# A change to a kernel

A Trainium2 kernel in raw Bass. Each change is traced through the code before it is run; then its result is given, and at the end why.

## The inputs

From the reference program:

~~~python
kernel_name = 'mk_vit_tower_d1_tok_img1024_r4_acc035'
~~~

The reference program's inputs, by name, type and shape:

~~~text
x: float32 [64, 3, 96, 96]
L0_tok_W1: float32 [768, 256]
L0_tok_b1: float32 [256]
L0_tok_W2: float32 [256, 256]
L0_tok_b2: float32 [256]
L0_attn_q_w: float32 [256, 256]
L0_attn_q_b: float32 [256]
L0_attn_k_w: float32 [256, 256]
L0_attn_k_b: float32 [256]
L0_attn_v_w: float32 [256, 256]
L0_attn_v_b: float32 [256]
L0_attn_o_w: float32 [256, 256]
L0_attn_o_b: float32 [256]
L0_ffn_task_ids: int32 [4]
L0_ffn_gw1: float32 [256, 512]
L0_ffn_gb1: float32 [512]
L0_ffn_gw2: float32 [512, 8]
L0_ffn_gb2: float32 [8]
L0_ffn_We1: float32 [8, 256, 512]
L0_ffn_be1: float32 [8, 512]
L0_ffn_We2: float32 [8, 512, 256]
L0_ffn_be2: float32 [8, 256]
L0_ffn_Ws1: float32 [256, 512]
L0_ffn_bs1: float32 [512]
L0_ffn_Ws2: float32 [512, 256]
L0_ffn_bs2: float32 [256]
~~~

## The kernel

This version passes the check below. Parts that the changes do not touch are left out, as marked.

~~~python
import concourse.bass as bass
from concourse import mybir
from contextlib import ExitStack
F32 = mybir.dt.float32
BF16 = mybir.dt.bfloat16
I32 = mybir.dt.int32
U32 = mybir.dt.uint32
ALU = mybir.AluOpType
ACT = mybir.ActivationFunctionType
AX = mybir.AxisListType
ds = bass.ds
P = 128
IMAGES, SEQ = 64, 36
D = 256
CD = D // P
KP = 768 // P
H, DH = 16, 16
HC = H // CD
HID = 512
CH = HID // P
E = 8
T = IMAGES * SEQ
NG = 3 * SEQ
GROUPS = -(-IMAGES // 3)
NL = T - (GROUPS - 1) * NG
ROW = D + 2
REGION = T + P
DUMMY = E * REGION
TILES = 2 * T // P + E - 1
EPS = 1e-5
QUART = 4
C_ID = 0
C_MASK = C_ID + P
C_HEAD = C_MASK + NG
C_TRI = C_HEAD + HC
C_IOTA = C_TRI + P
C_BASE = C_IOTA + E
C_LT = C_BASE + E
C_J = C_LT + E * E
C_TOK = C_J + TILES * E
C_PADT = C_TOK + GROUPS
C_VALID = C_PADT + 1
C_N = C_VALID + 1
CHOOSE = 4
ROUTE = 17
VGAP = P - DH
class Group:
    def __init__(self, turns, turn, r, count):
        self.turns, self.turn, self.r = turns, turn, r
        self.g = turn * turns + r
        self.par = r % 2
        known = isinstance(self.g, int)
        self.exists = not known or 0 <= self.g < count
        self.n = NL if known and self.g == GROUPS - 1 else NG
    def is_number(self, g):
        return isinstance(self.g, int) and self.g == g
    def use(self, slots):
        return self.turn * (self.turns // slots) + self.r // slots + 1
def wait(engine, semaphore, value):
    if isinstance(value, int) and value <= 0:
        return
    engine.wait_ge(semaphore, value)
def wait_alone(engine, semaphore, value):
    if isinstance(value, int) and value <= 0:
        return
    engine.wait_ge(semaphore, value)
    if not isinstance(value, int):
        engine.nop(nofuse=True)
def pipeline(engine, step, depth, count=GROUPS, turns=2):
    start = -(-(depth + 2) // turns) * turns
    stop = (count - 1) // turns * turns
    def run(turn, u):
        step(lambda s: Group(turns, turn + (u - s) // turns, (u - s) % turns, count))
    for t in range(start):
        run(t // turns, t % turns)
    with engine.Fori(start // turns, stop // turns) as turn:
        for u in range(turns):
            run(turn, u)
    for t in range(stop, count + depth):
        run(t // turns, t % turns)
def spread(ap, shape):
    return ap.unsqueeze(1).broadcast_to(shape)
def spread_in(ap, shape):
    return ap.unsqueeze(2).broadcast_to(shape)
def vit_kernel(nc, a):
    ctx = ExitStack()
    with ctx:
        def sb(name, shape, dt=F32):
            return ctx.enter_context(nc.sbuf_tensor(name, shape, dt))
        def sem(name):
            return ctx.enter_context(nc.semaphore(name))
        const = sb("const", [P, C_N])
# ... lines 93 to 109 left out
        gb1c, bs1c = cols[:, 3 * CD:3 * CD + CH], cols[:, 3 * CD + CH:3 * CD + 2 * CH]
        gb2c = cols[0:E, 3 * CD + 2 * CH:]
        rows = sb("rows", [P, 4 * D])
        b2r, vbr, obr, bs2r = (rows[:, i * D:(i + 1) * D] for i in range(4))
        we1 = sb("we1", [P, E * CD * HID])
        resid = sb("resid", [P, GROUPS * D])
        routed = sb("routed", [P, GROUPS * D])
        xn2t_all = sb("xn2t_all", [P, CD, T])
        expo = sb("expo", [P, 1])
        warm = sb("warm", [P, 1])
        arena = sb("arena", [P, E * CH * D + E * HID + E * D])
        we2 = arena[:, 0:E * CH * D]
        be1r = arena[:, E * CH * D:E * CH * D + E * HID]
# ... lines 123 to 136 left out
        def pair(*shape):
            return [piece(*shape), piece(*shape)]
# ... lines 139 to 160 left out
        xn2 = sb("xn2", [P, D])
        gh = [wqk[:, i, 0:CH * NG].rearrange("p (c n) -> p c n", c=CH) for i in range(2)]
        logit_t = [sb(f"logit_t{i}", [E, NG]) for i in range(2)]
        at_ = [E * CH * D]
        def batch(*shape):
            n = GROUPS
            for d in shape:
                n *= d
            v = arena[:, at_[0]:at_[0] + n]
            at_[0] += n
            if len(shape) == 1:
                return v.rearrange("p (g e) -> p g e", g=GROUPS)
            return v.rearrange("p (g k e) -> p g k e", g=GROUPS, k=shape[0])
        logit, order = sb("logit", [P, E]), sb("order", [P, E])
        whose = sb("whose", [P, E], U32)
        top, chosen = batch(E), batch(E)
        before = [batch(E) for i in range(2)]
        place_of, num, den = batch(E), batch(E), batch(E)
        topf, hot, hot_place = batch(2), batch(2, E), batch(2, E)
        gsum = batch(1)
        assert at_[0] <= E * CH * D + E * HID
        slot_f = sb("slot_f", [P, GROUPS * 2])
        gates = sb("gates", [P, GROUPS, 2])
        count_all = sb("count_all", [P, E])
        slot_i = [sb(f"slot_i{i}", [P, 2], U32) for i in range(2)]
        sent = [[sb(f"sent{k}{i}", [P, ROW]) for i in range(2)] for k in range(2)]
        pad = sb("pad", [P, ROW])
        tf = tokw[0:1, 0:8 * E + 5 * TILES * E]
        counts, ntile, start_t, end_t = (tf[:, i * E:(i + 1) * E] for i in range(4))
        wt = tf[:, 4 * E:5 * E]
        tb = [tf[:, 8 * E + i * TILES * E:8 * E + (i + 1) * TILES * E].rearrange("p (j e) -> p j e", e=E)
              for i in range(5)]
# ... lines 193 to 195 left out
        lt_tmp = sb("lt_tmp", [1, E * E])
        left = [0]
        def late(*shape):
            n = shape[0] * (shape[1] if len(shape) > 1 else 1)
            v = routed[:, left[0]:left[0] + n]
            left[0] += n
            assert left[0] <= GROUPS * D
            return v if len(shape) == 1 else v.rearrange("p (c n) -> p c n", c=shape[0])
        xe = [late(ROW) for i in range(4)]
        xe_t = [late(CD, P) for i in range(2)]
        epre = late(HID)
        ehid = [late(HID) for i in range(2)]
        ehid_t = [late(CH, P) for i in range(2)]
        ey = late(D)
        eout = [late(D) for i in range(2)]
        etok = [sb(f"etok{i}", [P, 1], U32) for i in range(4)]
        egate = [sb(f"egate{i}", [P, 1]) for i in range(4)]
        bank = [ctx.enter_context(nc.psum_tensor(f"bank{i}", [P, 512], F32)) for i in range(8)]
        def view(b, c, n):
            return bank[b][:, 0:c * NG].rearrange("p (c n) -> p c n", n=NG)[:, :, 0:n]
        S = {name: sem(name) for name in """
            const_in w1_in w2_in wqk_in wv_in wo_in cols_in rows_in gw1_in gw2_in ws1_in ws2_in we1_in late_in
            patch0_in patch1_in prep_dve prep_steps v_zeroed pool_steps
            emb_done pre_done tanh_done silu_done tok_done ln1_stat ln1_rstd ln1_done base_done t1_done xnt_ready
            qk_done v_done q_ready k_ready km_ready v_ready score_done smax_done diff_done exp_done pt_done
            probt_ready pv_done rsum_done rt_done rt_ready attt_ready o_done x1_done ln2_stat ln2_rstd ln2_done
            t3_done xn2t_ready routed_ready
            gh_done gelu_done logit_done logit_out logitt_done choose route htanh_done rank_done
            scatter0 scatter1 sent_steps sent_ready totals_done table_steps tabled pad_set pads_in padacc_in
            sh_done shgelu_done so_done acc_ready acc_in
            xe0_in xe1_in xe2_in xe3_in xet_done xet_ready meta_done eh_done epre_done egelu_done eht_done eht_ready
            ey_done eyb_done eout_ready ey_steps added out_done
        """.split()}
        block = ctx.enter_context(nc.Block())
        @block.sync
        def _(sp):
            def load(dst, src, s, n=16):
                sp.dma_start(dst, src).then_inc(S[s], 16)
            load(w1, a["w1"], "w1_in")
            def load_patch(G):
                if not G.exists:
                    return
                wait(sp, S["emb_done"], G.g - 1)
                if G.n == NG:
                    src = a["patch"][ds(G.g * P, P), :]
                else:
                    src = a["patch_last"]
                dst = patch[G.par][:, :, 0:G.n]
                sp.dma_start(dst, src.rearrange("p (k n) -> p k n", k=KP)).then_inc(S[f"patch{G.par}_in"], 16)
            load_patch(Group(2, 0, 0, GROUPS))
            load(cols[:], a["cols"], "cols_in")
# ... lines 247 to 253 left out
            def step(at):
                G = at(0)
                if isinstance(G.g, int) and G.g < 2:
                    return
                load_patch(G)
# ... lines 259 to 263 left out
            load(we1[:], a["we1"], "we1_in")
            sp.wait_ge(S["pv_done"], GROUPS)
            sp.wait_ge(S["rt_done"], GROUPS)
            load(we2, a["we2"], "late_in")
            sp.wait_ge(S["pad_set"], 1)
            sp.dma_start(a["slots"][DUMMY:DUMMY + P, :], pad[:]).then_inc(S["pads_in"], 16)
            sp.dma_start(a["acc"][T:T + P, :], pad[:, 0:D]).then_inc(S["acc_in"], 16)
            sp.wait_ge(S["tabled"], 1)
            for e in range(E):
                c = sp.value_load(count_i[0:1, e:e + 1], min_val=0, max_val=T)
                sp.dma_start(a["slots"][ds(c + e * REGION, P), :], pad[:]).then_inc(S["pads_in"], 16)
            sp.wait_ge(S["tabled"], 1)
            sp.wait_ge(S["sent_ready"], 1)
            load(be1r, a["be1"].broadcast_to([P, E * HID]), "late_in")
            load(be2r, a["be2"].broadcast_to([P, E * D]), "late_in")
            sp.wait_ge(S["pads_in"], 16 * (E + 1))
            sp.wait_ge(S["scatter0"], 16 * 2 * (GROUPS // 2))
            sp.wait_ge(S["scatter1"], 16 * 2 * (GROUPS // 2))
            def tile_load(j, u):
                r = sp.value_load(table[0:1, ds(j, 1)], min_val=0, max_val=DUMMY)
                wait(sp, S["xet_done"], j - 3)
                wait(sp, S["meta_done"], j - 3)
                sp.dma_start(xe[u], a["slots"][ds(r, P), :]).then_inc(S[f"xe{u}_in"], 16)
            for j in range(4):
                tile_load(j, j)
# ... lines 289 to 291 left out
            for j in range(TILES // 4 * 4, TILES):
                tile_load(j, j % 4)
            sp.wait_ge(S["added"], 16 * TILES)
        @block.tensor
        def _(pe):
# ... lines 297 to 318 left out
            def norm1_t(G):
                n = G.n
                if G.is_number(0):
                    pe.wait_ge(S["const_in"], 16)
                pe.wait_ge(S["ln1_done"], G.g + 1)
                for c in range(CD):
                    last = nc.tensor.transpose(bank[4][:, c * NG:c * NG + n], xn[0:n, c * P:(c + 1) * P],
                                               ident[0:n, 0:n])
                last.then_inc(S["t1_done"], 1)
            def project_qk(b, first, n):
                for c in range(CD):
                    m = first + c
                    for k in range(CD):
                        last = mm(bank[b][:, c * NG:c * NG + n], wqk[:, k, m * P:(m + 1) * P], xn_t[:, k, 0:n],
                                  start=k == 0, stop=k == CD - 1)
                last.then_inc(S["qk_done"], 1)
            def qkv(new, mid):
                G = new
                n = G.n
                if G.is_number(0):
                    for s in "wqk_in wv_in".split():
                        pe.wait_ge(S[s], 16)
                pe.wait_ge(S["xnt_ready"], G.g + 1)
                wait(pe, S["k_ready"], G.g)
                wait(pe, S["xn2t_ready"], G.g - 1)
                project_qk(6, CD, n)
                if mid.exists:
                    sums_t(mid)
                for k in range(CD):
                    last = mm(bank[5][0:n, 0:D], xn_t[:, k, 0:n], wv[:, k, :], start=k == 0, stop=k == CD - 1)
                last.then_inc(S["v_done"], 1)
                wait(pe, S["probt_ready"], G.g * 4)
                project_qk(0, 0, n)
# ... lines 352 to 362 left out
            def probs_t(G, j):
                n = G.n
                pe.wait_ge(S["exp_done"], G.g * 4 + j + 1)
                for i in range(QUART):
                    last = nc.tensor.transpose(bank[j][0:n, i * NG:i * NG + n], prob[0:n, j * QUART + i, 0:n],
                                               ident[0:n, 0:n])
                last.then_inc(S["pt_done"], 1)
            def values(G, j):
                n = G.n
                pe.wait_ge(S["v_ready"], G.g + 1)
                wait(pe, S["attt_ready"], G.g)
                c = j * QUART // HC
                pe.wait_ge(S["probt_ready"], G.g * 4 + j + 1)
                for h in range(j * QUART, (j + 1) * QUART):
                    at = VGAP + h * P - DH * (h % HC)
                    last = mm(bank[7][:, c * NG:c * NG + n], v_wide[G.par][0:n, at:at + P], prob_t[0:n, h, 0:n],
                              start=h % HC == 0, stop=h % HC == HC - 1)
                if h == H - 1:
                    last.then_inc(S["pv_done"], 1)
# ... lines 382 to 402 left out
            def norm2_t(G):
                n = G.n
                pe.wait_ge(S["ln2_done"], G.g + 1)
                for c in range(CD):
                    last = nc.tensor.transpose(bank[6][:, c * NG:c * NG + n], xn2[0:n, c * P:(c + 1) * P],
                                               ident[0:n, 0:n])
                last.then_inc(S["t3_done"], 1)
            def step_a(at):
# ... lines 411 to 420 left out
                    probs_t(mid, 0)
                    probs_t(mid, 1)
                    probs_t(mid, 2)
                    values(mid, 0)
                    probs_t(mid, 3)
                    values(mid, 1)
                if new.exists:
                    norm1_t(new)
                if old.exists:
                    norm2_t(old)
                if mid.exists:
                    values(mid, 2)
                    values(mid, 3)
                if new.exists:
                    qkv(new, mid)
                elif mid.exists:
                    sums_t(mid)
            pipeline(pe, step_a, 2)
            def route_hidden(G):
                n = G.n
                wait(pe, S["gelu_done"], G.g - 1)
                for m in range(CH):
                    for k in range(CD):
                        last = mm(bank[G.par][:, m * NG:m * NG + n], gw1[:, k, m * P:(m + 1) * P],
                                  xn2t_all[:, k, ds(G.g * NG, n)], start=k == 0, stop=k == CD - 1)
                last.then_inc(S["gh_done"], 1)
            def route_logits(G):
                n = G.n
                pe.wait_ge(S["gelu_done"], G.g + 1)
                wait(pe, S["logit_out"], G.g - 1)
                for c in range(CH):
                    last = mm(bank[2 + G.par][0:E, 0:n], gw2[:, c, :], gh[G.par][:, c, 0:n], start=c == 0,
                              stop=c == CH - 1)
                last.then_inc(S["logit_done"], 1)
            def logits_t(G):
                n = G.n
                wait(pe, S["choose"], (G.g - 2) * CHOOSE + 1)
                wait_alone(pe, S["logit_out"], G.g + 1)
                nc.tensor.transpose(bank[4 + G.par][0:n, 0:E], logit_t[G.par][:, 0:n], ident[0:E, 0:E]).then_inc(
                    S["logitt_done"], 1)
            def step_b(at):
                new, mid, old = at(0), at(1), at(2)
                if new.exists:
                    route_hidden(new)
                if mid.exists:
                    route_logits(mid)
                if old.exists:
                    logits_t(old)
            pe.wait_ge(S["gw1_in"], 16)
            pe.wait_ge(S["gw2_in"], 16)
            pe.wait_ge(S["xn2t_ready"], GROUPS)
            pe.wait_ge(S["probt_ready"], 4 * GROUPS)
            pipeline(pe, step_b, 2)
            def rank():
                pe.wait_ge(S["route"], 11)
                ranks = bank[6][0:NG, 0:GROUPS * E]
                mm(ranks, tri[0:NG, 0:NG], chosen[0:NG].rearrange("p g e -> p (g e)"), start=True, stop=False)
                mm(ranks, ones[0:NG, 0:NG], before[1][0:NG].rearrange("p g e -> p (g e)"), start=False,
                   stop=True).then_inc(S["rank_done"], 1)
                mm(bank[7][0:1, 0:E], ones[0:NG, 0:1], count_all[0:NG, :], start=True, stop=True).then_inc(
                    S["totals_done"], 1)
            def shared_hidden(G):
                n = G.n
                wait(pe, S["shgelu_done"], G.g - 1)
                for m in range(CH):
                    for k in range(CD):
                        last = mm(bank[G.par][:, m * NG:m * NG + n], ws1[:, k, m * P:(m + 1) * P],
                                  xn2t_all[:, k, ds(G.g * NG, n)], start=k == 0, stop=k == CD - 1)
                last.then_inc(S["sh_done"], 1)
            def shared_out(G):
                n = G.n
                if G.is_number(0):
                    pe.wait_ge(S["choose"], CHOOSE * GROUPS)
                pe.wait_ge(S["shgelu_done"], G.g + 1)
                wait(pe, S["acc_ready"], G.g - 1)
# ... lines 496 to 499 left out
            def step_c(at):
                if at(0).exists:
                    shared_hidden(at(0))
                if at(1).exists:
                    shared_out(at(1))
                if at(0).is_number(2):
                    rank()
# ... lines 507 to 515 left out
            def expert_of(G):
                return pe.value_load(table[0:1, ds(G.g + TILES, 1)], min_val=0, max_val=E - 1)
            def rows_t(G):
                u4 = G.r
                wait(pe, S["xet_ready"], G.g - 1)
                pe.wait_ge(S[f"xe{u4}_in"], 16 * G.use(4))
                for c in range(CD):
                    last = nc.tensor.transpose(bank[G.par][:, c * P:(c + 1) * P], xe[u4][:, c * P:(c + 1) * P],
                                               ident[:, :])
                last.then_inc(S["xet_done"], 1)
            def up(G):
                e = expert_of(G)
                pe.wait_ge(S["xet_ready"], G.g + 1)
                wait(pe, S["epre_done"], G.g - 1)
                for k in range(CD):
                    last = mm(bank[2 + G.par][:, :], xe_t[G.par][:, k, :], we1[:, ds(e * (CD * HID) + k * HID, HID)],
                              start=k == 0, stop=k == CD - 1)
                last.then_inc(S["eh_done"], 1)
            def hidden_t(G):
                pe.wait_ge(S["egelu_done"], G.g + 1)
                wait(pe, S["eht_ready"], G.g - 1)
                for c in range(CH):
                    last = nc.tensor.transpose(bank[4 + G.par][:, c * P:(c + 1) * P], ehid[G.par][:, c * P:(c + 1) * P],
                                               ident[:, :])
                last.then_inc(S["eht_done"], 1)
            def down(G):
                e = expert_of(G)
                pe.wait_ge(S["eht_ready"], G.g + 1)
                wait(pe, S["ey_steps"], (G.g - 2) * 2 + 1)
                for c in range(CH):
                    last = mm(bank[6 + G.par][:, 0:D], ehid_t[G.par][:, c, :], we2[:, ds(e * (CH * D) + c * D, D)],
                              start=c == 0, stop=c == CH - 1)
                last.then_inc(S["ey_done"], 1)
            def step_d(at):
                if at(1).exists:
                    up(at(1))
                if at(0).exists:
                    rows_t(at(0))
                if at(3).exists:
                    down(at(3))
                if at(2).exists:
                    hidden_t(at(2))
            pipeline(pe, step_d, 3, TILES, 4)
        @block.scalar
        def _(act):
            def act_tanh(G):
                wait(act, S["silu_done"], G.g)
                act.wait_ge(S["pre_done"], G.g + 1)
                nc.scalar.activation(tanh_h[:, :, 0:G.n], pre[:, :, 0:G.n], ACT.Tanh, scale=0.5).then_inc(
                    S["tanh_done"], 1)
            def act_rt(G):
                act.wait_ge(S["rt_done"], G.g + 1)
                nc.scalar.copy(rsum_t[:, :, 0:G.n], view(4, 2 * CD, G.n)[:, CD:, :]).then_inc(S["rt_ready"], 1)
            def act_exp(G, j):
                n = G.n
                act.wait_ge(S["diff_done"], G.g * 4 + j + 1)
                wait(act, S["pt_done"], (G.g - 1) * 4 + j + 1)
                wait(act, S["rsum_done"], (G.g - 1) * 3 + 1)
                nc.scalar.activation(prob[0:n, j * QUART:(j + 1) * QUART, 0:n], diff[j % 2][0:n, :, 0:n], ACT.Exp,
                                     scale=DH ** -0.5).then_inc(S["exp_done"], 1)
            def act_probt(G, j):
                n = G.n
                act.wait_ge(S["pt_done"], G.g * 4 + j + 1)
                wait(act, S["pv_done"], G.g)
                nc.scalar.copy(prob_t[0:n, j * QUART:(j + 1) * QUART, 0:n], view(j, QUART, n)[0:n]).then_inc(
                    S["probt_ready"], 1)
            def act_xnt(G):
                act.wait_ge(S["t1_done"], G.g + 1)
                nc.scalar.copy(xn_t[:, :, 0:G.n], view(4, CD, G.n)).then_inc(S["xnt_ready"], 1)
            def act_xn2t(G):
                act.wait_ge(S["t3_done"], G.g + 1)
                nc.scalar.copy(xn2t_all[:, :, ds(G.g * NG, G.n)], view(6, CD, G.n)).then_inc(S["xn2t_ready"], 1)
            def act_qk(G, i, dst, b):
                n = G.n
                act.wait_ge(S["qk_done"], G.g * 2 + i + 1)
                for c in range(CD):
                    m = (1 - i) * CD + c
                    last = nc.scalar.activation(dst[:, c, 0:n], bank[b][:, c * NG:c * NG + n], ACT.Identity,
                                                bias=qkbc[:, m:m + 1])
                last.then_inc(S["q_ready" if i else "k_ready"], 1)
            def step_a(at):
# ... lines 597 to 617 left out
                if new.exists:
                    act_qk(new, 1, q_t[new.par], 0)
            act.wait_ge(S["cols_in"], 16)
            nc.scalar.activation(warm[:], cols[:, 0:1], ACT.Tanh)
            pipeline(act, step_a, 2)
            def act_gelu(G):
                n = G.n
                act.wait_ge(S["gh_done"], G.g + 1)
                wait(act, S["logit_done"], G.g - 1)
                for m in range(CH):
                    last = nc.scalar.activation(gh[G.par][:, m, 0:n], bank[G.par][:, m * NG:m * NG + n], ACT.Gelu,
                                                bias=gb1c[:, m:m + 1])
                last.then_inc(S["gelu_done"], 1)
            def step_b(at):
                if at(0).exists:
                    act_gelu(at(0))
            pipeline(act, step_b, 2)
            act.wait_ge(S["route"], 10)
            nc.scalar.activation(num[0:NG], num[0:NG], ACT.Tanh, scale=0.5).then_inc(S["htanh_done"], 1)
            def act_shared(G):
                n = G.n
                act.wait_ge(S["sh_done"], G.g + 1)
                act.wait_ge(S["logit_done"], GROUPS)
                wait(act, S["so_done"], G.g - 1)
                for m in range(CH):
                    last = nc.scalar.activation(gh[G.par][:, m, 0:n], bank[G.par][:, m * NG:m * NG + n],
                                                ACT.Gelu_apprx_tanh, bias=bs1c[:, m:m + 1])
                last.then_inc(S["shgelu_done"], 1)
            def acc_store(G):
                act.wait_ge(S["acc_ready"], G.g + 1)
                act.dma_start(a["acc"][ds(G.g * NG, G.n), :], resid[0:G.n, ds(G.g * D, D)]).then_inc(S["acc_in"], 16)
            def step_c(at):
                if at(0).exists:
                    act_shared(at(0))
                if at(2).exists:
                    acc_store(at(2))
            pipeline(act, step_c, 2)
            def act_rows(G):
                act.wait_ge(S["xet_done"], G.g + 1)
                nc.scalar.copy(xe_t[G.par][:, :, :], bank[G.par][:, 0:D].rearrange("p (c n) -> p c n", c=CD)).then_inc(
                    S["xet_ready"], 1)
            def act_egelu(G):
                act.wait_ge(S["epre_done"], G.g + 1)
                wait(act, S["eht_done"], G.g - 1)
                nc.scalar.activation(ehid[G.par][:, :], epre[:, :], ACT.Gelu_apprx_tanh).then_inc(S["egelu_done"], 1)
            def step_d(at):
                if at(0).exists:
                    act_rows(at(0))
                if at(1).exists:
                    act_egelu(at(1))
            pipeline(act, step_d, 3, TILES, 4)
        @block.vector
        def _(dve):
            V = nc.vector
# ... lines 672 to 677 left out
            def dve_pre(G):
                n = G.n
                dve.wait_ge(S["emb_done"], G.g + 1)
                wait(dve, S["silu_done"], G.g)
                for m in range(CD):
                    last = V.tensor_scalar(pre[:, m, 0:n], bank[4][:, m * NG:m * NG + n], b1c[:, m:m + 1], None,
                                           ALU.add)
                last.then_inc(S["pre_done"], 1)
            def dve_silu(G):
                n = G.n
                dve.wait_ge(S["tanh_done"], G.g + 1)
                wait(dve, S["tok_done"], G.g)
                V.scalar_tensor_tensor(out=silu[:, :, 0:n], in0=tanh_h[:, :, 0:n], scalar=1.0, in1=pre[:, :, 0:n],
                                       op0=ALU.add, op1=ALU.mult).then_inc(S["silu_done"], 1)
            def largest(G, j):
                n = G.n
                dve.wait_ge(S["score_done"], G.g * 4 + j + 1)
                wait(dve, S["diff_done"], (G.g - 1) * 4 + j + 1)
                V.reduce_max(smax[0:n, j * QUART:(j + 1) * QUART], view(j, QUART, n)[0:n], AX.X).then_inc(
                    S["smax_done"], 1)
            def below(G, j):
                n = G.n
                dve.wait_ge(S["smax_done"], G.g * 4 + j + 1)
                wait(dve, S["exp_done"], G.g * 4 + j - 1)
                V.tensor_tensor(diff[j % 2][0:n, :, 0:n], view(j, QUART, n)[0:n],
                                spread_in(smax[0:n, j * QUART:(j + 1) * QUART], [n, QUART, n]),
                                ALU.subtract).then_inc(S["diff_done"], 1)
# ... lines 705 to 713 left out
            def dve_norm1(G):
                n = G.n
                dve.wait_ge(S["ln1_rstd"], G.g * 2 + 2)
                wait(dve, S["t1_done"], G.g)
                V.tensor_scalar(xn[0:n, :], tok[0:n, :], mv[0:n, 0, 0:1], rstd[0:n, 0, :], ALU.subtract,
                                ALU.mult).then_inc(S["ln1_done"], 1)
# ... lines 720 to 729 left out
            def dve_norm2(G):
                n = G.n
                dve.wait_ge(S["ln2_rstd"], G.g * 2 + 2)
                wait(dve, S["t3_done"], G.g)
                wait(dve, S["routed_ready"], G.g)
                V.tensor_scalar(xn2[0:n, :], resid[0:n, ds(G.g * D, D)], mv[0:n, 1, 0:1], rstd[0:n, 1, :],
                                ALU.subtract, ALU.mult).then_inc(S["ln2_done"], 1)
# ... lines 737 to 746 left out
            def dve_attention(G):
                n = G.n
                dve.wait_ge(S["pv_done"], G.g + 1)
                dve.wait_ge(S["rt_ready"], G.g + 1)
                wait(dve, S["o_done"], G.g)
                V.tensor_tensor(att_t[:, :, 0:n], view(7, CD, n), rsum_t[:, :, 0:n], ALU.mult).then_inc(
                    S["attt_ready"], 1)
            def dve_values(G):
                n = G.n
                dve.wait_ge(S["v_done"], G.g + 1)
                dst = v_wide[G.par][0:n, VGAP:].rearrange("p (h d) -> p h d", d=P)[:, :, 0:DH]
                V.tensor_tensor(dst, bank[5][0:n, 0:D].rearrange("p (h d) -> p h d", d=DH),
                                vbr[0:n, :].rearrange("p (h d) -> p h d", d=DH), ALU.add).then_inc(S["v_ready"], 1)
# ... lines 760 to 793 left out
            def dve_logits(G):
                wait(dve, S["logitt_done"], G.g - 1)
                dve.wait_ge(S["logit_done"], G.g + 1)
                V.tensor_scalar(logit_t[G.par][:, 0:G.n], bank[2 + G.par][0:E, 0:G.n], gb2c, None, ALU.add).then_inc(
                    S["logit_out"], 1)
            def choose(G):
                n = G.n
                r = S["choose"]
                dve.wait_ge(S["logitt_done"], G.g + 1)
                V.tensor_copy(logit[0:n, :], bank[4 + G.par][0:n, 0:E]).then_inc(r, 1)
                wait_alone(dve, r, G.g * CHOOSE + 1)
                V.max(order[0:n, :], logit[0:n, :]).then_inc(r, 1)
                wait_alone(dve, r, G.g * CHOOSE + 2)
                V.max_index(whose[0:n, :], order[0:n, :], logit[0:n, :]).then_inc(r, 1)
                V.tensor_copy(of_group(top, E, G), order[0:n, :])
                dve.wait_ge(r, G.g * CHOOSE + 3)
                V.tensor_copy(of_group(topf, 2, G), whose[0:n, 0:2]).then_inc(r, 1)
            def of_group(x, width, G):
                return x[0:G.n].rearrange("p g e -> p (g e)")[:, ds(G.g * width, width)]
            def step_b(at):
                if at(1).exists:
                    dve_logits(at(1))
                if at(2).exists:
                    choose(at(2))
            dve.wait_ge(S["pv_done"], GROUPS)
            V.memset(top[:, GROUPS - 1, :], 0.0)
            V.memset(topf[:, GROUPS - 1, :], 0.0).then_inc(S["prep_dve"], 1)
            dve.wait_ge(S["prep_dve"], 2)
            pipeline(dve, step_b, 2)
            def dve_shared(G):
                n = G.n
                r = resid[0:n, ds(G.g * D, D)]
                dve.wait_ge(S["so_done"], G.g + 1)
                V.tensor_tensor(r, bank[4 + G.par][0:n, 0:D], r, ALU.add).then_inc(S["acc_ready"], 1)
            rt = S["route"]
            nth = [0]
            def after(instruction):
                nth[0] += 1
                instruction.then_inc(rt, 1)
                dve.wait_ge(rt, nth[0])
            dve.wait_ge(S["choose"], CHOOSE * GROUPS)
            a2 = lambda x: x[0:NG]
            four = [NG, GROUPS, 2, E]
# ... lines 837 to 841 left out
            V.memset(before[0][:, 0:1, :], 0.0)
            after(V.tensor_copy(a2(before[0])[:, 1:, :], a2(chosen)[:, 0:GROUPS - 1, :]))
            for i in range(5):
                old, new, by = a2(before[i % 2]), a2(before[(i + 1) % 2]), 1 << i
                V.tensor_copy(new[:, 0:by, :], old[:, 0:by, :])
                after(V.tensor_tensor(new[:, by:, :], old[:, by:, :], old[:, 0:GROUPS - by, :], ALU.add))
            after(V.tensor_tensor(a2(num), a2(top), a2(top)[:, :, 0:1].broadcast_to([NG, GROUPS, E]), ALU.subtract))
            after(V.tensor_tensor(count_all[0:NG, :], a2(before[1])[:, GROUPS - 1, :], a2(chosen)[:, GROUPS - 1, :],
                                  ALU.add))
            dve.wait_ge(S["htanh_done"], 1)
            after(V.tensor_scalar(a2(den), a2(num), -1.0, 1.0, ALU.mult, ALU.add))
            after(V.reciprocal(a2(den), a2(den)))
            after(V.scalar_tensor_tensor(out=a2(num).rearrange("p g e -> p (g e)"),
                                         in0=a2(num).rearrange("p g e -> p (g e)"), scalar=1.0,
                                         in1=a2(den).rearrange("p g e -> p (g e)"), op0=ALU.add, op1=ALU.mult))
            after(V.reduce_sum(a2(gsum).rearrange("p g e -> p (g e)"), a2(num), AX.X))
            after(V.reciprocal(a2(gsum), a2(gsum)))
            after(V.tensor_tensor(gates[0:NG], a2(num)[:, :, 0:2], a2(gsum).broadcast_to([NG, GROUPS, 2]), ALU.mult))
            assert nth[0] == ROUTE, nth[0]
            dve.wait_ge(S["routed_ready"], GROUPS)
            dve.wait_ge(S["pool_steps"], GROUPS)
            for g in range(2):
                dve_shared(Group(2, 0, g, GROUPS))
            dve.wait_ge(S["rank_done"], 1)
# ... lines 866 to 871 left out
            def then(instruction):
                done[0] += 1
                instruction.then_inc(st, 1)
                dve.wait_ge(st, done[0])
            def by_expert(x):
                return spread(x, [1, TILES, E])
# ... lines 878 to 892 left out
            def table_rest():
                jv = const[0:1, C_J:C_J + TILES * E].rearrange("p (j e) -> p j e", e=E)
                then(V.tensor_tensor(tb[0], jv, by_expert(start_t), ALU.is_ge))
                then(V.tensor_tensor(tb[1], jv, by_expert(end_t), ALU.is_lt))
                then(V.tensor_tensor(tb[0], tb[0], tb[1], ALU.mult))
                then(V.scalar_tensor_tensor(out=tb[2], in0=jv, scalar=float(P), in1=by_expert(wt), op0=ALU.mult,
                                            op1=ALU.add))
            def table_sums():
                then(V.tensor_tensor(tb[3], tb[0], tb[2], ALU.mult))
                then(V.tensor_tensor(tb[4], tb[0], by_expert(const[0:1, C_IOTA:C_IOTA + E]), ALU.mult))
                then(V.reduce_sum(table_f[:, 0:TILES], tb[3], AX.X))
                then(V.reduce_sum(table_f[:, TILES:2 * TILES], tb[4], AX.X))
            def table_idle():
                then(V.reduce_sum(table_f[:, 2 * TILES:], tb[0], AX.X))
                then(V.tensor_scalar(table_f[:, 2 * TILES:], table_f[:, 2 * TILES:], -float(DUMMY), float(DUMMY),
                                     ALU.mult, ALU.add))
                then(V.tensor_tensor(table_f[:, 0:TILES], table_f[:, 0:TILES], table_f[:, 2 * TILES:], ALU.add))
                V.tensor_copy(table[:, :], table_f[:, 0:2 * TILES]).then_inc(S["tabled"], 1)
            def build(G):
                n = G.n
                st = S["sent_steps"]
                wait(dve, S[f"scatter{G.par}"], (G.use(2) - 1) * 32)
                for k in range(2):
                    out = sent[k][G.par]
                    V.tensor_copy(out[0:n, 0:D], routed[0:n, ds(G.g * D, D)])
                    V.tensor_copy(out[0:n, D:D + 1], const[0:n, ds(G.g + C_TOK, 1)])
                    V.tensor_copy(out[0:n, D + 1:D + 2],
                                  gates[0:n].rearrange("p g k -> p (g k)")[:, ds(G.g * 2 + k, 1)])
                V.tensor_copy(slot_i[G.par][0:n, :], slot_f[0:n, ds(G.g * 2, 2)]).then_inc(S["sent_ready"], 1)
            def step_c(at):
                if at(1).exists and not (at(1).is_number(0) or at(1).is_number(1)):
                    dve_shared(at(1))
                if at(0).exists:
                    build(at(0))
                for g, table_part in enumerate((table_first, table_rest, table_sums, table_idle)):
                    if at(0).is_number(g + 2):
                        table_part()
            pipeline(dve, step_c, 3)
            def expert_of(G):
                return dve.value_load(table[0:1, ds(G.g + TILES, 1)], min_val=0, max_val=E - 1)
            def dve_epre(G):
                e = expert_of(G)
                dve.wait_ge(S["eh_done"], G.g + 1)
                wait(dve, S["egelu_done"], G.g)
                V.tensor_tensor(epre[:, :], bank[2 + G.par][:, :], be1r[:, ds(e * HID, HID)], ALU.add).then_inc(
                    S["epre_done"], 1)
            def dve_eht(G):
                dve.wait_ge(S["eht_done"], G.g + 1)
                V.tensor_copy(ehid_t[G.par][:, :, :],
                              bank[4 + G.par][:, :].rearrange("p (c n) -> p c n", c=CH)).then_inc(S["eht_ready"], 1)
            def dve_meta(G):
                dve.wait_ge(S[f"xe{G.r}_in"], 16 * G.use(4))
                wait(dve, S["added"], (G.g - 3) * 16)
                V.tensor_copy(etok[G.r][:, :], xe[G.r][:, D:D + 1])
                V.tensor_copy(egate[G.r][:, :], xe[G.r][:, D + 1:D + 2]).then_inc(S["meta_done"], 1)
            def dve_ey(G):
                e = expert_of(G)
                dve.wait_ge(S["ey_done"], G.g + 1)
                dve.wait_ge(S["meta_done"], G.g + 1)
                V.tensor_tensor(ey[:, :], bank[6 + G.par][:, 0:D], be2r[:, ds(e * D, D)], ALU.add).then_inc(
                    S["ey_steps"], 1)
                wait(dve, S["added"], (G.g - 1) * 16)
                dve.wait_ge(S["ey_steps"], G.g * 2 + 1)
                V.tensor_scalar(eout[G.par][:, :], ey[:, :], egate[G.r][:, :], None, ALU.mult).then_inc(
                    S["ey_steps"], 1)
            def step_d(at):
                if at(3).exists:
                    dve_eht(at(3))
                if at(1).exists:
                    dve_epre(at(1))
                    dve_meta(at(1))
                if at(3).exists:
                    dve_ey(at(3))
            dve.wait_ge(S["late_in"], 48)
            pipeline(dve, step_d, 3, TILES, 4)
        @block.gpsimd
        def _(pool):
            G_ = nc.gpsimd
            G_.memset(expo[:], -0.5)
            G_.memset(v_wide[0], 0.0)
            G_.memset(v_wide[1], 0.0).then_inc(S["v_zeroed"], 1)
            G_.memset(pad[:], 0.0).then_inc(S["prep_steps"], 1)
            pool.wait_ge(S["const_in"], 16)
            pool.wait_ge(S["prep_steps"], 1)
            G_.tensor_copy(pad[:, D:D + 1], const[:, C_PADT:C_PADT + 1]).then_inc(S["pad_set"], 1)
            pool.wait_ge(S["rows_in"], 16)
            def pool_rstd(G, i, stat_sem, steps, rstd_sem):
                n = G.n
                wait_alone(pool, S[stat_sem], (G.g + 1) * steps)
                G_.tensor_scalar(rstd[0:n, i, :], mv[0:n, i, 1:2], EPS, None, ALU.add).then_inc(S[rstd_sem], 1)
                pool.wait_ge(S[rstd_sem], G.g * 2 + 1)
                G_.tensor_tensor(rstd[0:n, i, :], rstd[0:n, i, :], expo[0:n, :], ALU.pow).then_inc(S[rstd_sem], 1)
            def pool_base(G):
                n = G.n
                G_.tensor_tensor(resid[0:n, ds(G.g * D, D)], tok[0:n, :], obr[0:n, :], ALU.add).then_inc(
                    S["base_done"], 1)
            def pool_keep(G):
                n = G.n
                r = resid[0:n, ds(G.g * D, D)]
                wait_alone(pool, S["ln2_done"], G.g + 1)
                G_.tensor_copy(routed[0:n, ds(G.g * D, D)], xn2[0:n, :]).then_inc(S["routed_ready"], 1)
                G_.tensor_tensor(r, r, bs2r[0:n, :], ALU.add).then_inc(S["pool_steps"], 1)
            def pool_keys(G):
                n = G.n
                pool.wait_ge(S["k_ready"], G.g + 1)
                for c in range(CD):
                    last = G_.tensor_tensor(km[G.par][:, c * HC:(c + 1) * HC, 0:n],
                                            spread(k_t[:, c, 0:n], [P, HC, n]),
                                            spread_in(const[:, C_HEAD:C_HEAD + HC], [P, HC, n]), ALU.mult)
                    last.then_inc(S["km_ready"], 1)
# ... lines 1003 to 1014 left out
            pipeline(pool, step_a, 2)
            def send(G):
                n = G.n
                wait_alone(pool, S["sent_ready"], G.g + 1)
                for k in range(2):
                    G_.indirect_dma_start(
                        out=a["slots"], out_offset=bass.IndirectOffsetOnAxis(ap=slot_i[G.par][0:n, k:k + 1], axis=0),
                        in_=sent[k][G.par][0:n, :], in_offset=None).then_inc(S[f"scatter{G.par}"], 16)
            def step_c(at):
                if at(0).exists:
                    send(at(0))
            pipeline(pool, step_c, 1)
            def add_rows(G):
                pool.wait_ge(S["ey_steps"], (G.g + 1) * 2)
                wait_alone(pool, S["added"], G.g * 16)
                G_.indirect_dma_start(
                    out=a["acc"], out_offset=bass.IndirectOffsetOnAxis(ap=etok[G.r][:, 0:1], axis=0),
                    in_=eout[G.par][:, :], in_offset=None, compute_op=ALU.add).then_inc(S["added"], 16)
            def step_d(at):
                if at(3).exists:
                    add_rows(at(3))
            pool.wait_ge(S["acc_in"], 16 * (GROUPS + 1))
            pipeline(pool, step_d, 3, TILES, 4)
            pool.wait_ge(S["added"], 16 * TILES)
def constants():
    import numpy as np
# ... lines 1041 to 1057 left out
def kernel(**inputs):
# ... lines 1059 to 1062 left out
    C, G, PS = 3, 6, 16
    def chunks(w):
        return np.ascontiguousarray(w.reshape(-1, P, w.shape[-1]).transpose(1, 0, 2))
# ... lines 1066 to 1092 left out
    a = {k[3:]: nc.dram_tensor(k, v.shape, F32, kind="ExternalInput").ap() for k, v in arrays.items()}
    a["slots"] = nc.dram_tensor("slots", [DUMMY + P, ROW], F32, kind="Internal").ap()
    a["acc"] = nc.dram_tensor("out_acc", [T + P, D], F32, kind="ExternalOutput").ap()
# ... lines 1096 to 1099 left out
~~~

## The check

Each version is built for the chip and then run in the instruction-level simulator with its race detector on. The run must end, and the outputs must be finite and agree with the reference within bounds. A version can fail by a data race, a semaphore race, a deadlock, NaN or inf, wrong values, a read of memory that it has not written, or a refusal by the build. The simulator fills memory that was never written with NaN and refuses most reads of bytes that still belong to an earlier tile.

## Change 1, to the kernel above

~~~diff
--- before.py
+++ after.py
@@ -23,7 +23,7 @@
 NG = 3 * SEQ
 GROUPS = -(-IMAGES // 3)
 NL = T - (GROUPS - 1) * NG
-ROW = D + 2
+ROW = D + 1 + E
 REGION = T + P
 DUMMY = E * REGION
 TILES = 2 * T // P + E - 1
@@ -41,8 +41,9 @@
 C_PADT = C_TOK + GROUPS
 C_VALID = C_PADT + 1
 C_N = C_VALID + 1
-CHOOSE = 4
-ROUTE = 17
+CHOOSE = 5
+ROUTE = 16
+SENDS = 4
 VGAP = P - DH
 class Group:
     def __init__(self, turns, turn, r, count):
@@ -113,7 +114,7 @@
         b2r, vbr, obr, bs2r = (rows[:, i * D:(i + 1) * D] for i in range(4))
         we1 = sb("we1", [P, E * CD * HID])
         resid = sb("resid", [P, GROUPS * D])
-        routed = sb("routed", [P, GROUPS * D])
+        routed = sb("routed", [P, GROUPS * ROW])
         xn2t_all = sb("xn2t_all", [P, CD, T])
         expo = sb("expo", [P, 1])
         warm = sb("warm", [P, 1])
@@ -173,17 +174,16 @@
             return v.rearrange("p (g k e) -> p g k e", g=GROUPS, k=shape[0])
         logit, order = sb("logit", [P, E]), sb("order", [P, E])
         whose = sb("whose", [P, E], U32)
-        top, chosen = batch(E), batch(E)
+        chosen = batch(E)
         before = [batch(E) for i in range(2)]
         place_of, num, den = batch(E), batch(E), batch(E)
         topf, hot, hot_place = batch(2), batch(2, E), batch(2, E)
         gsum = batch(1)
         assert at_[0] <= E * CH * D + E * HID
         slot_f = sb("slot_f", [P, GROUPS * 2])
-        gates = sb("gates", [P, GROUPS, 2])
         count_all = sb("count_all", [P, E])
-        slot_i = [sb(f"slot_i{i}", [P, 2], U32) for i in range(2)]
-        sent = [[sb(f"sent{k}{i}", [P, ROW]) for i in range(2)] for k in range(2)]
+        slot_now = [sb(f"slot_now{i}", [P, 2], U32) for i in range(SENDS)]
+        sent = [sb(f"sent{i}", [P, ROW]) for i in range(SENDS)]
         pad = sb("pad", [P, ROW])
         tf = tokw[0:1, 0:8 * E + 5 * TILES * E]
         counts, ntile, start_t, end_t = (tf[:, i * E:(i + 1) * E] for i in range(4))
@@ -199,7 +199,7 @@
             n = shape[0] * (shape[1] if len(shape) > 1 else 1)
             v = routed[:, left[0]:left[0] + n]
             left[0] += n
-            assert left[0] <= GROUPS * D
+            assert left[0] <= GROUPS * ROW
             return v if len(shape) == 1 else v.rearrange("p (c n) -> p c n", c=shape[0])
         xe = [late(ROW) for i in range(4)]
         xe_t = [late(CD, P) for i in range(2)]
@@ -221,7 +221,7 @@
             probt_ready pv_done rsum_done rt_done rt_ready attt_ready o_done x1_done ln2_stat ln2_rstd ln2_done
             t3_done xn2t_ready routed_ready
             gh_done gelu_done logit_done logit_out logitt_done choose route htanh_done rank_done
-            scatter0 scatter1 sent_steps sent_ready totals_done table_steps tabled pad_set pads_in padacc_in
+            scatter0 scatter1 scatter2 scatter3 sent_steps sent_ready totals_done table_steps tabled pad_set pads_in padacc_in
             sh_done shgelu_done so_done acc_ready acc_in
             xe0_in xe1_in xe2_in xe3_in xet_done xet_ready meta_done eh_done epre_done egelu_done eht_done eht_ready
             ey_done eyb_done eout_ready ey_steps added out_done
@@ -277,8 +277,8 @@
             load(be1r, a["be1"].broadcast_to([P, E * HID]), "late_in")
             load(be2r, a["be2"].broadcast_to([P, E * D]), "late_in")
             sp.wait_ge(S["pads_in"], 16 * (E + 1))
-            sp.wait_ge(S["scatter0"], 16 * 2 * (GROUPS // 2))
-            sp.wait_ge(S["scatter1"], 16 * 2 * (GROUPS // 2))
+            for i in range(SENDS):
+                sp.wait_ge(S[f"scatter{i}"], 16 * 2 * len(range(i, GROUPS, SENDS)))
             def tile_load(j, u):
                 r = sp.value_load(table[0:1, ds(j, 1)], min_val=0, max_val=DUMMY)
                 wait(sp, S["xet_done"], j - 3)
@@ -424,12 +424,12 @@
                     values(mid, 0)
                     probs_t(mid, 3)
                     values(mid, 1)
+                    values(mid, 2)
                 if new.exists:
                     norm1_t(new)
                 if old.exists:
                     norm2_t(old)
                 if mid.exists:
-                    values(mid, 2)
                     values(mid, 3)
                 if new.exists:
                     qkv(new, mid)
@@ -472,7 +472,7 @@
             pe.wait_ge(S["probt_ready"], 4 * GROUPS)
             pipeline(pe, step_b, 2)
             def rank():
-                pe.wait_ge(S["route"], 11)
+                pe.wait_ge(S["route"], 10)
                 ranks = bank[6][0:NG, 0:GROUPS * E]
                 mm(ranks, tri[0:NG, 0:NG], chosen[0:NG].rearrange("p g e -> p (g e)"), start=True, stop=False)
                 mm(ranks, ones[0:NG, 0:NG], before[1][0:NG].rearrange("p g e -> p (g e)"), start=False,
@@ -632,7 +632,7 @@
                 if at(0).exists:
                     act_gelu(at(0))
             pipeline(act, step_b, 2)
-            act.wait_ge(S["route"], 10)
+            act.wait_ge(S["choose"], CHOOSE * GROUPS)
             nc.scalar.activation(num[0:NG], num[0:NG], ACT.Tanh, scale=0.5).then_inc(S["htanh_done"], 1)
             def act_shared(G):
                 n = G.n
@@ -805,7 +805,7 @@
                 V.max(order[0:n, :], logit[0:n, :]).then_inc(r, 1)
                 wait_alone(dve, r, G.g * CHOOSE + 2)
                 V.max_index(whose[0:n, :], order[0:n, :], logit[0:n, :]).then_inc(r, 1)
-                V.tensor_copy(of_group(top, E, G), order[0:n, :])
+                V.tensor_scalar(of_group(num, E, G), logit[0:n, :], order[0:n, 0:1], None, ALU.subtract).then_inc(r, 1)
                 dve.wait_ge(r, G.g * CHOOSE + 3)
                 V.tensor_copy(of_group(topf, 2, G), whose[0:n, 0:2]).then_inc(r, 1)
             def of_group(x, width, G):
@@ -816,7 +816,7 @@
                 if at(2).exists:
                     choose(at(2))
             dve.wait_ge(S["pv_done"], GROUPS)
-            V.memset(top[:, GROUPS - 1, :], 0.0)
+            V.memset(num[:, GROUPS - 1, :], 0.0)
             V.memset(topf[:, GROUPS - 1, :], 0.0).then_inc(S["prep_dve"], 1)
             dve.wait_ge(S["prep_dve"], 2)
             pipeline(dve, step_b, 2)
@@ -845,7 +845,6 @@
                 old, new, by = a2(before[i % 2]), a2(before[(i + 1) % 2]), 1 << i
                 V.tensor_copy(new[:, 0:by, :], old[:, 0:by, :])
                 after(V.tensor_tensor(new[:, by:, :], old[:, by:, :], old[:, 0:GROUPS - by, :], ALU.add))
-            after(V.tensor_tensor(a2(num), a2(top), a2(top)[:, :, 0:1].broadcast_to([NG, GROUPS, E]), ALU.subtract))
             after(V.tensor_tensor(count_all[0:NG, :], a2(before[1])[:, GROUPS - 1, :], a2(chosen)[:, GROUPS - 1, :],
                                   ALU.add))
             dve.wait_ge(S["htanh_done"], 1)
@@ -856,7 +855,9 @@
                                          in1=a2(den).rearrange("p g e -> p (g e)"), op0=ALU.add, op1=ALU.mult))
             after(V.reduce_sum(a2(gsum).rearrange("p g e -> p (g e)"), a2(num), AX.X))
             after(V.reciprocal(a2(gsum), a2(gsum)))
-            after(V.tensor_tensor(gates[0:NG], a2(num)[:, :, 0:2], a2(gsum).broadcast_to([NG, GROUPS, 2]), ALU.mult))
+            rows_out = routed[0:NG, :].rearrange("p (g r) -> p g r", g=GROUPS)
+            V.tensor_copy(rows_out[:, :, D:D + 1], const[0:NG, C_TOK:C_TOK + GROUPS].unsqueeze(2))
+            after(V.tensor_tensor(rows_out[:, :, D + 1:], a2(num), a2(gsum).broadcast_to([NG, GROUPS, E]), ALU.mult))
             assert nth[0] == ROUTE, nth[0]
             dve.wait_ge(S["routed_ready"], GROUPS)
             dve.wait_ge(S["pool_steps"], GROUPS)
@@ -910,24 +911,18 @@
                 V.tensor_copy(table[:, :], table_f[:, 0:2 * TILES]).then_inc(S["tabled"], 1)
             def build(G):
                 n = G.n
-                st = S["sent_steps"]
-                wait(dve, S[f"scatter{G.par}"], (G.use(2) - 1) * 32)
-                for k in range(2):
-                    out = sent[k][G.par]
-                    V.tensor_copy(out[0:n, 0:D], routed[0:n, ds(G.g * D, D)])
-                    V.tensor_copy(out[0:n, D:D + 1], const[0:n, ds(G.g + C_TOK, 1)])
-                    V.tensor_copy(out[0:n, D + 1:D + 2],
-                                  gates[0:n].rearrange("p g k -> p (g k)")[:, ds(G.g * 2 + k, 1)])
-                V.tensor_copy(slot_i[G.par][0:n, :], slot_f[0:n, ds(G.g * 2, 2)]).then_inc(S["sent_ready"], 1)
+                wait(dve, S[f"scatter{G.r}"], (G.use(SENDS) - 1) * 32)
+                V.tensor_copy(sent[G.r][0:n, :], routed[0:n, ds(G.g * ROW, ROW)])
+                V.tensor_copy(slot_now[G.r][0:n, :], slot_f[0:n, ds(G.g * 2, 2)]).then_inc(S["sent_ready"], 1)
             def step_c(at):
-                if at(1).exists and not (at(1).is_number(0) or at(1).is_number(1)):
-                    dve_shared(at(1))
+                if at(3).exists and not (at(3).is_number(0) or at(3).is_number(1)):
+                    dve_shared(at(3))
                 if at(0).exists:
                     build(at(0))
                 for g, table_part in enumerate((table_first, table_rest, table_sums, table_idle)):
-                    if at(0).is_number(g + 2):
+                    if at(3).is_number(g + 1):
                         table_part()
-            pipeline(dve, step_c, 3)
+            pipeline(dve, step_c, 6, GROUPS, SENDS)
             def expert_of(G):
                 return dve.value_load(table[0:1, ds(G.g + TILES, 1)], min_val=0, max_val=E - 1)
             def dve_epre(G):
@@ -936,15 +931,14 @@
                 wait(dve, S["egelu_done"], G.g)
                 V.tensor_tensor(epre[:, :], bank[2 + G.par][:, :], be1r[:, ds(e * HID, HID)], ALU.add).then_inc(
                     S["epre_done"], 1)
+                dve.wait_ge(S[f"xe{G.r}_in"], 16 * G.use(4))
+                wait(dve, S["added"], (G.g - 3) * 16)
+                V.tensor_copy(etok[G.r][:, :], xe[G.r][:, D:D + 1])
+                V.tensor_copy(egate[G.r][:, :], xe[G.r][:, ds(e + (D + 1), 1)]).then_inc(S["meta_done"], 1)
             def dve_eht(G):
                 dve.wait_ge(S["eht_done"], G.g + 1)
                 V.tensor_copy(ehid_t[G.par][:, :, :],
                               bank[4 + G.par][:, :].rearrange("p (c n) -> p c n", c=CH)).then_inc(S["eht_ready"], 1)
-            def dve_meta(G):
-                dve.wait_ge(S[f"xe{G.r}_in"], 16 * G.use(4))
-                wait(dve, S["added"], (G.g - 3) * 16)
-                V.tensor_copy(etok[G.r][:, :], xe[G.r][:, D:D + 1])
-                V.tensor_copy(egate[G.r][:, :], xe[G.r][:, D + 1:D + 2]).then_inc(S["meta_done"], 1)
             def dve_ey(G):
                 e = expert_of(G)
                 dve.wait_ge(S["ey_done"], G.g + 1)
@@ -960,7 +954,6 @@
                     dve_eht(at(3))
                 if at(1).exists:
                     dve_epre(at(1))
-                    dve_meta(at(1))
                 if at(3).exists:
                     dve_ey(at(3))
             dve.wait_ge(S["late_in"], 48)
@@ -990,7 +983,7 @@
                 n = G.n
                 r = resid[0:n, ds(G.g * D, D)]
                 wait_alone(pool, S["ln2_done"], G.g + 1)
-                G_.tensor_copy(routed[0:n, ds(G.g * D, D)], xn2[0:n, :]).then_inc(S["routed_ready"], 1)
+                G_.tensor_copy(routed[0:n, ds(G.g * ROW, D)], xn2[0:n, :]).then_inc(S["routed_ready"], 1)
                 G_.tensor_tensor(r, r, bs2r[0:n, :], ALU.add).then_inc(S["pool_steps"], 1)
             def pool_keys(G):
                 n = G.n
@@ -1018,12 +1011,13 @@
                 wait_alone(pool, S["sent_ready"], G.g + 1)
                 for k in range(2):
                     G_.indirect_dma_start(
-                        out=a["slots"], out_offset=bass.IndirectOffsetOnAxis(ap=slot_i[G.par][0:n, k:k + 1], axis=0),
-                        in_=sent[k][G.par][0:n, :], in_offset=None).then_inc(S[f"scatter{G.par}"], 16)
+                        out=a["slots"],
+                        out_offset=bass.IndirectOffsetOnAxis(ap=slot_now[G.r][0:n, k:k + 1], axis=0),
+                        in_=sent[G.r][0:n, :], in_offset=None).then_inc(S[f"scatter{G.r}"], 16)
             def step_c(at):
                 if at(0).exists:
                     send(at(0))
-            pipeline(pool, step_c, 1)
+            pipeline(pool, step_c, 1, GROUPS, SENDS)
             def add_rows(G):
                 pool.wait_ge(S["ey_steps"], (G.g + 1) * 2)
                 wait_alone(pool, S["added"], G.g * 16)
~~~

### Trace

1. Inventory, in diff order.
 - `ROW` 258→265; `CHOOSE` 5, `ROUTE` 16, `SENDS` 4.
 - `routed` is [P, 22*265]. `top` and `gates` go; `slot_now` and `sent` have four slots each; `late` bound follows.
 - Semaphores `scatter2`, `scatter3` are added; SP's final scatter waits are rewritten.
 - PE: `values(mid, 2)` moves ahead of `norm1_t`/`norm2_t`; `rank` waits `route` 10.
 - ACT: tanh on `num` waits `choose`.
 - DVE: `choose` writes `num`; a memset of `num`; the `num` subtract goes from the route chain; token and gate columns go into `routed`; `build` is two copies; `step_c` has four turns, depth 6; meta merges into `dve_epre`.
 - Pool: `pool_keep` offset is `G.g * ROW`; `send` uses `slot_now[G.r]`, four turns.

2. Space. `routed` grows 198*4 = 792 B, `sent` 112, `pad` 28, slots 16; `gates` returns 176. The net is about 0.8 KB; the full total needs left-out lines. The `late` pieces: 4*265 + 512 + 512 + 1024 + 1024 + 256 + 512 = 4900, below 5830. `batch` shrinks by 176 floats.

3. `CHOOSE` = 5. The increments are copy (1), max (2), max_index (3), subtract (4), topf (5). For G=0 the waits are 1, 2, 3; for G=1 they are 6, 7, 8; the last group ends at 110. Subtract reads `order` after wait 2, so the read is ordered. Could subtract's increment meet the wait for 3? It is behind max_index in one strict FIFO, so value 3 comes from max_index. `logits_t` waits `(G.g - 2) * CHOOSE + 1`, the bank-reading copy: right.

4. Does anything order the subtract's read of `logit` against the next group's copy into `logit`? Earlier, max_index was the last reader and was waited for. Now the next copy waits only on `logitt_done`, and `logits_t(G+1)` depends on `dve_logits(G+1)`, issued before `choose(G)`. So only the Vector queue separates them: subtract, topf copy, `dve_logits`, then the copy. The Trainium skill gives ScalarE/VectorE queues as strict FIFO, and its stale case is a read after a write; here the read comes first with two instructions between. The value is safe; a small doubt about the race detector stays.

5. Who fills `num` before ACT reads `num[0:NG]`? Groups 0..20 write 108 partitions; group 21 writes 36 and the memset supplies the rest, waited through `prep_dve`. ACT waits 5*22 = 110, behind all subtracts. The shifted `batch` addresses still lie in the be1 part of the arena. The memset follows DVE's own first phase and `pv_done`; the `choose` writes follow `xn2t_ready` at 22. The piece layout is partly left out, so that overlap cannot be fully checked. The be1 load waits `sent_ready` 1 and `tabled`, after the printed `num`/`gsum` readers.

6. Arithmetic. Formerly sorted logits minus the maximum gave exp via tanh, divided by the sum over eight, first two kept. Now the same is done in expert order with the same sum, and expert e's gate is column 257+e. `egate` reads `ds(e + (D + 1), 1)`, at most column 264 of 265. A pad row has token in D and zeros elsewhere, so its gate is 0. Values agree.

7. Route counts. The old chain was 3 left-out + 1 + 5 + 1 + 1 + 6 = 17. Dropping one gives 16, which meets the assert. `count_all` is number 3+1+5+1 = 10, which is what `rank` waits for; `before[1]` is number 9.

8. Row columns. `rows_out[:, :, D:D + 1]` is [108,22,1] and the const view unsqueezed is the same; gates are [108,22,8], as is broadcast `gsum`. Does the write collide with Pool's `routed` copies? `dve_norm2` orders copies 0..20 through `routed_ready`; copy 21 is not waited for until after the chain. Its columns are 5565..5820, while DVE writes 5821..5829 in that group: disjoint bytes. `build` reads full rows only after `routed_ready` 22 and the last `after`. Closed by disjoint columns.

9. Four-slot send. `use(4)` is turn+1, so `build` waits 32*turn on `scatter{r}`: group 0 zero, group 4 waits 32, group 20 waits 160. Each group adds two increments of 16, and group G's DMAs cannot start before its build, so the wait value is the maximum then possible. Pool waits `sent_ready` G+1. SP waits 192, 192, 160, 160, for 6, 6, 5, 5 groups, all full totals. Only then does `tile_load` overwrite `routed`.

10. DVE pipeline: start = 8, stop = 20, loop turns 2..4, tail t = 20..27. `at(3).is_number(1..4)` falls at t = 4..7, all in the prologue, so all four table parts are emitted. `dve_shared` runs for groups 2..21 at t = 5..24; 0 and 1 are done before. Deadlock? PE's rank follows `shared_out(1)`; `shared_out(4)` needs `acc_ready` 3, from t=5, whose builds 4 and 5 need only the sends of 0 and 1. Pool's sends need nothing from PE or SP. No cycle in the printed lines.

11. `par` for four turns is r%2, equal to g%2, so `dve_shared` reads bank 4+par as before. `tabled` is incremented at t=7; SP's waits then proceed, and DVE's `late_in` 48 comes after the loop.

12. Merged meta: `xe_in` at 16*use(4), then `added` (G-3)*16, then both copies and `meta_done`. Order relative to `dve_ey` at(3) is unchanged. `add_rows` still waits for `ey_steps`, which follows `meta_done`.

13. `values(mid, 2)` before `norm1_t`: it needs `probt_ready` 4G+3. Would ACT do `act_xnt`, which needs `t1_done`, before `act_probt(mid, 2)`? ACT's `step_a` order is left out, so that cannot be decided. `pt_done` for j=2 and 3 precedes it on PE, so PE itself already supplies what `act_probt(2)` needs. Accumulation in bank 7: c=1 starts at h=8 after c=0 closed at h=7, the same matmul order as before.

14. Weighing. Counts, slots, columns and phases all agree. The riskiest new access is the subtract's `logit` read against the next copy, closed by the in-order Vector queue; second is the PE move against an unseen ACT order. The forecast is a pass.

Verdict before the run: it passes the check (chance of passing: 75 in 100).

### Result

The version failed with a data race.

~~~text
RaceCondition: Single-core race (core 0)
WRITE(logit) without proper synchronization with prior op READ(logit) which is DVE instruction #540, but this WRITE is only synchronized with DVE instructions through #539.
Prior Instruction I-4365 : DVE TensorScalarPtr out=[dt.float32@arena_set+8896:[[14336, 108], [1, 8]]] in=[dt.float32@logit_set:[[8, 108], [1, 8]], dt.float32@order_set:[[8, 108], [1, 1]]] op0=AluOpType.subtract reverse0=False op1=AluOpType.bypass reverse1=False apply_transpose=False is_tensor_scalar_addr=False is_scalar_tensor_tensor=False is_tensor_tensor_scan=False negate_second_output=False  update:S[choose]++1
Current Instruction I-4372 : DVE TensorCopy wait:S[logitt_done]>=2 out=[dt.float32@logit_set:[[8, 108], [1, 8]]] in=[dt.float32@bank5_set:[[512, 108], [1, 8]]]  update:S[choose]++1
~~~

## Trying a fix

Step 4 names this pair: the prior `subtract` reads `logit` for group 0, and the current `TensorCopy`, waiting `logitt_done` 2, writes `logit` for group 1. Queue order does not satisfy the detector. Waiting for `choose` 4 instead of 3 before the `topf` copy covers that read.

~~~diff
--- before.py
+++ after.py
@@ -807,5 +807,5 @@
                 V.max_index(whose[0:n, :], order[0:n, :], logit[0:n, :]).then_inc(r, 1)
                 V.tensor_scalar(of_group(num, E, G), logit[0:n, :], order[0:n, 0:1], None, ALU.subtract).then_inc(r, 1)
-                dve.wait_ge(r, G.g * CHOOSE + 3)
+                dve.wait_ge(r, G.g * CHOOSE + 4)
                 V.tensor_copy(of_group(topf, 2, G), whose[0:n, 0:2]).then_inc(r, 1)
             def of_group(x, width, G):
~~~

The subtract supplies increment 4 and the `topf` copy supplies 5, so the wait can always be met and also covers `max_index`. The next writes of `logit` and `order` follow it in the queue. No count or space changes. The left-out arena layout under `num` and the strided `routed` columns beside Pool's last copy could still hide a second fault; a pass is more likely. Chance of passing: 84 in 100.

The patched version passed the check.

The pass confirms that a completion wait on the subtract cures the race, and that the overlays and counts which the forecast left open raise no second fault in this check; the patched version was not run on a chip. The change is kept whole. What is given up is the `topf` copy's freedom to start before the subtract has finished. No other place needs mending for this fault.

## Why change 1 failed

The rule comes from the message: this detector does not accept DVE issue order for a read followed by a write. A completion wait or an explicit drain must cover the reader.

Before the change the kept `+ 3` did that, because `V.max_index` was the last reader of `logit` and the `top` copy read only `order`.

On a chip harm is unlikely (not run): the Trainium skill's VectorE page measures stale data only for a read after a write, and one intervening op removed it. Its queues are strict FIFO, and the `topf` copy and `dve_logits` stand between.

The trace in hindsight. Step 4 found the exact pair and then closed it wrongly. "So only the Vector queue separates them" was correct, but "The value is safe" was taken as the answer for a check that runs a race detector. Step 4 did keep "a small doubt about the race detector"; step 14 dropped that doubt with "closed by the in-order Vector queue".

The printed code pointed the other way. The `wait_alone` lines in `choose` and the waits in `after` and `then` order DVE against DVE. Step 3 had listed subtract as increment 4 and the waits for G=0 as 1, 2, 3, so no `choose` wait before the next copy reached the new last reader; step 4 had shown that `logitt_done` did not reach it either.

A small slip: step 10 puts build 5 ahead of the `dve_shared` call at t=5, though `step_c` emits `dve_shared` first. The no-cycle conclusion is unaffected, and the patched version ran to the end.

To carry over. When an added instruction becomes the last reader of a reused buffer, recount the semaphore waits that precede the next write. One of them must cover the new reader's completion, by its own increment, by that of a later compute instruction on the same engine, or through another engine that waited for one of these, or an explicit drain of that engine must stand between the read and the write, because this race detector does not accept DVE queue order for a write after a read.
